# A change to a kernel

A Trainium2 kernel in Tile for eight cores. Each change is traced through the code before it is run; then its result is given, and at the end why.

## The inputs

From the reference program:

~~~python
kernel_name = 'mk_vit_tower_d1_tok_img768_r4_e8acd8'
~~~

The reference program's inputs, by name, type and shape, before any split over the cores:

~~~text
x: bfloat16 [64, 3, 224, 224]
L0_tok_freq_weight_h: bfloat16 [16]
L0_tok_freq_weight_w: bfloat16 [9]
L0_tok_proj_w: bfloat16 [192, 432]
L0_tok_proj_b: bfloat16 [192]
L0_tok_cls_token: bfloat16 [1, 1, 192]
L0_tok_position_embeddings: bfloat16 [1, 197, 192]
L0_attn_A_re: bfloat16 [192, 64]
L0_attn_A_im: bfloat16 [192, 64]
L0_attn_B_mat: bfloat16 [192, 64]
L0_attn_C_mat: bfloat16 [192, 64]
L0_attn_delta: bfloat16 [192]
L0_ffn_router_w: bfloat16 [192, 8]
L0_ffn_w_gate: bfloat16 [8, 192, 192]
L0_ffn_w_up: bfloat16 [8, 192, 192]
L0_ffn_w_down: bfloat16 [8, 192, 192]
L0_ffn_ws_gate: bfloat16 [192, 768]
L0_ffn_ws_up: bfloat16 [192, 768]
L0_ffn_ws_down: bfloat16 [768, 192]
L0_ffn_sg_w: bfloat16 [192, 1]
L0_ffn_sg_b: bfloat16 [1]
~~~

## The kernel

This version passes the check below.

~~~python
import math
import ml_dtypes
import numpy as np
from concourse import bass, mybir
from concourse.libnrt import PhysicalAddress, get_dma_mask_from_physical, logical_to_physical_core_id
BF = mybir.dt.bfloat16
F32 = mybir.dt.float32
I32 = mybir.dt.int32
U32 = mybir.dt.uint32
A = mybir.AluOpType
ACTF = mybir.ActivationFunctionType
CORES = ("core_a", "core_b", "hbm")
GROUPS = [list(range(8))]
NB = 8
NP = 99
D = 192
def input_shard_spec():
    return {
        "x": (CORES, None, None, None),
        "L0_attn_A_re": (CORES, None),
        "L0_attn_A_im": (CORES, None),
        "L0_attn_B_mat": (CORES, None),
        "L0_attn_C_mat": (CORES, None),
        "L0_attn_delta": (CORES,),
    }
def _bf(a):
    return np.ascontiguousarray(a).astype(ml_dtypes.bfloat16)
def _consts():
    n = 394
    c = {}
    l = 2 * np.arange(NP)[:, None] + np.arange(2)[None, :]
    valid = (l < 197).astype(np.float64)
    f = np.arange(198).reshape(2, NP)
    ang = 2 * np.pi * ((l[:, :, None, None] * f[None, None]) % n) / n
    co, si = np.cos(ang), np.sin(ang)
    si[:, :, 0, 0] = 0
    si[:, :, 1, NP - 1] = 0
    fw = np.concatenate([co, -si], axis=2) * valid[:, :, None, None]
    fw_ = fw.reshape(NP, -1)
    w = np.full((2, NP), 2.0 / n)
    w[0, 0] = w[1, NP - 1] = 1.0 / n
    ic = np.concatenate([co * w, -si * w], axis=2) * valid[:, :, None, None]
    c["fwic"] = _bf(np.concatenate([fw_, ic.transpose(3, 2, 1, 0).reshape(NP, -1)], axis=1))
    l2, l1 = np.arange(32)[:, None], np.arange(7)[None, :]
    lk = 32 * l1 + l2
    ang = 2 * np.pi * ((lk[:, :, None, None] * f[None, None]) % n) / n
    co, si = np.cos(ang), np.sin(ang)
    si[:, :, 0, 0] = 0
    si[:, :, 1, NP - 1] = 0
    kd = np.concatenate([co, -si], axis=2) * (lk < 197)[:, :, None, None]
    c["kd"] = _bf(np.tile(kd.reshape(32, -1), (2, 1)))
    kh, kw = np.arange(16)[:, None, None, None], np.arange(9)[None, :, None, None]
    ph, pw = np.arange(16)[None, None, :, None], np.arange(16)[None, None, None, :]
    g = np.cos(2 * np.pi * ((kh * ph + kw * pw) % 16) / 16) / 16
    g = g.reshape(2, 72, 256).transpose(1, 0, 2)
    c["g"] = np.ascontiguousarray(g.reshape(72, -1).astype(np.float32))
    sel = np.zeros((16, 3, 72))
    for a in range(8):
        for b in range(9):
            sel[a, 0, a * 9 + b] = 1
            sel[8 + a, 1, a * 9 + b] = 1
            sel[b, 2, a * 9 + b] = 1
    cb = np.zeros((128, 344))
    cb[:, 0:128] = np.eye(128)
    cb[0:16, 128:344] = sel.reshape(16, -1)
    c["cb"] = _bf(cb)
    lv = np.concatenate([np.arange(32), 32 * np.arange(7), 32 * np.arange(7), [1, 1]]).astype(np.float64)
    im = (np.arange(128) >= 64).astype(np.float64)[:, None]
    phs = np.concatenate(
        [
            np.broadcast_to(-0.25 * im, (128, 32)),
            np.broadcast_to(0.25 * im, (128, 7)),
            np.broadcast_to(0.25 + 0.25 * im, (128, 7)),
            np.zeros((128, 1)),
            np.full((128, 1), -0.25),
        ],
        axis=1,
    ) + 0.25
    c["lp"] = np.ascontiguousarray(
        np.concatenate(
            [np.broadcast_to(lv, (128, 48)), phs, np.broadcast_to(np.arange(8.0), (128, 8))], axis=1
        ).astype(np.float32)
    )
    c["z"] = np.zeros((1, 6144), dtype=ml_dtypes.bfloat16)
    return c
def kernel(tc, ins, outs):
    nc = tc.nc
    ins = {k: v[tuple(slice(None) for _ in v.shape)] for k, v in ins.items()}
    out = outs[0]
    V, S, T, Pq = nc.vector, nc.scalar, nc.tensor, nc.gpsimd
    con = {k: nc.inline_tensor(v, name=f"c_{k}") for k, v in _consts().items()}
    from contextlib import ExitStack
    with ExitStack() as es:
        cp = es.enter_context(tc.sbuf_pool(name="cp", bufs=1))
        wk = es.enter_context(tc.sbuf_pool(name="wk", bufs=2))
        pa = es.enter_context(tc.psum_pool(name="pa", bufs=2))
        psa = es.enter_context(tc.psum_pool(name="psa", bufs=4))
        psy = es.enter_context(tc.psum_pool(name="psy", bufs=1))
        early = ExitStack()
        ep = early.enter_context(tc.sbuf_pool(name="ep", bufs=1))
        x = ins["x"]
        nat = ep.tile([24, 4, 2, 64], BF, name="nat")
        xh = ep.tile([112, 3, 3584], BF, name="xh")
        cb = cp.tile([128, 344], BF, name="cb")
        dlt = ep.tile([128, 24], BF, name="dlt")
        lp = cp.tile([128, 104], F32, name="lp")
        def ld(eng, o, i):
            eng.dma_start(out=o, in_=i)
        def ldnat(eng, i):
            src = ins[("L0_attn_A_re", "L0_attn_A_im", "L0_attn_B_mat", "L0_attn_C_mat")[i]]
            ld(eng, nat[:, i], src.unsqueeze(1).broadcast_to([24, 2, 64]))
        warm = ep.tile([128, 1], F32, name="warm")
        nc.vector.memset(warm[:], 0.0)
        ldnat(nc.sync, 0)
        ldnat(nc.scalar, 1)
        ld(nc.sync, lp[:], con["lp"][:, :])
        ldnat(nc.scalar, 3)
        ldnat(nc.sync, 2)
        ld(nc.scalar, dlt[:], ins["L0_attn_delta"][:].partition_broadcast(128))
        ld(nc.sync, cb[:], con["cb"][:, :])
        for c in range(3):
            ld(nc.sync, xh[:, c, :], x[:, c].rearrange("b (n p) w -> b n (p w)", n=14))
        idn = cb[:, 0:128]
        sel = cb[0:16, 128:344].rearrange("p (a b) -> p a b", a=3)
        io8 = lp[0:NP, 96:104]
        pwn = ep.tile([96, 2, 432], BF, name="pwn")
        fwh = ep.tile([16, 2], BF, name="fwh")
        gm = ep.tile([72, 2, 256], F32, name="gm")
        nc.vector.memset(fwh[:], 0.0)
        ld(nc.gpsimd, pwn[:], ins["L0_tok_proj_w"].rearrange("(k p) f -> p k f", k=2))
        ld(nc.gpsimd, gm[:], con["g"][:, :].rearrange("p (a b) -> p a b", a=2))
        ld(nc.gpsimd, fwh[:, 0:1], ins["L0_tok_freq_weight_h"].unsqueeze(1))
        ld(nc.gpsimd, fwh[0:9, 1:2], ins["L0_tok_freq_weight_w"].unsqueeze(1))
        posb = cp.tile([NP, 2, D], F32, name="posb")
        posn = ep.tile([NP, 2, D], BF, name="posn")
        clsn = ep.tile([1, D], BF, name="clsn")
        pbb = ep.tile([NP, D], BF, name="pbb")
        pe = ins["L0_tok_position_embeddings"]
        V.memset(posn[:], 0.0)
        ld(nc.gpsimd, posn[0:98], pe[0, 0:196, :].rearrange("(p c) e -> p c e", c=2))
        ld(nc.gpsimd, posn[98:99, 0, :], pe[0, 196:197, :])
        ld(nc.gpsimd, clsn[:], ins["L0_tok_cls_token"][0])
        ld(nc.gpsimd, pbb[:], ins["L0_tok_proj_b"][:].partition_broadcast(NP))
        kd = ep.tile([64, 7, 4, NP], BF, name="kd")
        ld(nc.sync, kd[:], con["kd"][:, :].rearrange("p (a b c) -> p a b c", a=7, b=4))
        fwic = cp.tile([NP, 2, 792], BF, name="fwic")
        ld(nc.sync, fwic[:], con["fwic"][:, :].rearrange("p (a b) -> p a b", a=2))
        G = [cp.tile([NP, 8, 768], BF, name=f"G{j}") for j in range(4)]
        ld(nc.sync, G[1][:].rearrange("p a b -> p (a b)"), con["z"][0:1, :].broadcast_to([NP, 6144]))
        fw = fwic[:, 0].rearrange("p (a b c) -> p a b c", a=2, b=4)
        ic = fwic[:, 1].rearrange("p (a b c) -> p a b c", a=4, b=2)
        rw = cp.tile([128, 2, 9], BF, name="rw")
        V.memset(rw[:, 1, :], 0.0)
        sgb = cp.tile([NP, 1], BF, name="sgb")
        for r0, r1, k in ((0, 128, 0), (128, 192, 1)):
            ld(nc.sync, rw[0 : r1 - r0, k, 0:8], ins["L0_ffn_router_w"][r0:r1, :])
            ld(nc.sync, rw[0 : r1 - r0, k, 8:9], ins["L0_ffn_sg_w"][r0:r1, :])
        ld(nc.sync, sgb[:], ins["L0_ffn_sg_b"][:].partition_broadcast(NP))
        wsg = cp.tile([128, 768], BF, name="wsg")
        wsu = cp.tile([128, 768], BF, name="wsu")
        wsl = cp.tile([128, 768], BF, name="wsl")
        wsd = cp.tile([128, 6, D], BF, name="wsd")
        weg = cp.tile([128, 8, D], BF, name="weg")
        weu = cp.tile([128, 8, D], BF, name="weu")
        wel = cp.tile([128, 8, D], BF, name="wel")
        wed = cp.tile([128, 12, D], BF, name="wed")
        ld(nc.sync, wsl[0:64], ins["L0_ffn_ws_gate"][128:192, :])
        ld(nc.sync, wsl[64:128], ins["L0_ffn_ws_up"][128:192, :])
        ld(nc.sync, wsg[:], ins["L0_ffn_ws_gate"][0:128, :])
        ld(nc.sync, wsu[:], ins["L0_ffn_ws_up"][0:128, :])
        ld(nc.sync, wsd[:], ins["L0_ffn_ws_down"].rearrange("(m p) d -> p m d", p=128))
        every = cp.tile([NP, 8, 4, 24], BF, name="every")
        mine = ep.tile([NP, 4, 24], BF, name="mine")
        def tt(o, a, b, op, eng=V):
            eng.tensor_tensor(out=o, in0=a, in1=b, op=op)
        xt = cp.tile([128, 6, NB, 198], BF, name="xt")
        V.memset(xt[:, :, :, 0:1], 0.0)
        V.memset(xt[:, :, :, 197:198], 0.0)
        def reorder(c, eng):
            xr_ = ep.tile([112, 14, 256], BF, name="xr_", bufs=3)
            eng.tensor_copy(
                xr_[:].rearrange("p nw (ph pw) -> p nw ph pw", ph=16),
                xh[:, c, :].rearrange("p (ph nw pw) -> p nw ph pw", ph=16, nw=14),
            )
            return xr_
        def patch(c, xr_, n, eng):
            hh, wh = n // 2, n % 2
            tps = psa.tile([128, 7, 112], BF, name="ps")
            for nw in range(7):
                T.transpose(tps[:, nw, :], xr_[:, 7 * wh + nw, 128 * hh : 128 * hh + 128], idn[0:112, 0:112])
            dst = xt[:, 2 * c + hh, :, 1:197].rearrange("p b (h w) -> p b h w", w=14)[:, :, :, 7 * wh : 7 * wh + 7]
            sv = tps[:].rearrange("p w (b h) -> p b h w", b=8)
            if eng is S:
                S.copy(dst, sv)
            else:
                eng.tensor_copy(dst, sv)
        with tc.manual_schedule():
            tp = psa.tile([128, 4, 24], BF, name="ps")
            for i in range(4):
                T.transpose(tp[:, i, :], nat[:, i].rearrange("p a b -> p (a b)"), idn[0:24, 0:24])
            pr = ep.tile([128, 4, 24], F32, name="pr")
            V.tensor_copy(pr[:], tp[:])
            dl = ep.tile([128, 24], F32, name="dl")
            V.tensor_copy(dl[:], dlt[:])
            sm = ep.tile([128, 16, 24], F32, name="sm")
            are, aim, bm, cm = (pr[:, i, :] for i in range(4))
            dr, di = sm[:, 0], sm[:, 1]
            tt(dr, dl[:], are, A.mult)
            V.scalar_tensor_tensor(out=di, in0=dl[:], scalar=1.0 / (2 * math.pi), in1=aim, op0=A.mult, op1=A.mult)
            th = ep.tile([128, 24, 48], F32, name="th")
            t2 = ep.tile([128, 24, 48], F32, name="t2")
            sn = th
            ex = ep.tile([128, 24, 39], F32, name="ex")
            MAGIC = 12582912.0
            ND = 18
            def angle_steps(eng, d0, d1):
                n = d1 - d0
                o, o2 = th[:, d0:d1], t2[:, d0:d1]
                return [
                    lambda: tt(o, di[:, d0:d1].unsqueeze(2).broadcast_to([128, n, 48]), lp[:, 0:48].unsqueeze(1).broadcast_to([128, n, 48]), A.mult, eng),
                    lambda: tt(o, o, lp[:, 48:96].unsqueeze(1).broadcast_to([128, n, 48]), A.add, eng),
                    lambda: eng.tensor_scalar(out=o2, in0=o, scalar1=MAGIC, scalar2=MAGIC, op0=A.add, op1=A.subtract),
                    lambda: tt(o, o, o2, A.subtract, eng),
                ]
            S.activation(out=warm[:], in_=warm[:], func=ACTF.Exp)
            tt(ex[:], dr.unsqueeze(2).broadcast_to([128, 24, 39]), lp[:, 0:39].unsqueeze(1).broadcast_to([128, 24, 39]), A.mult)
            for f in angle_steps(Pq, ND, 24):
                f()
            pc = ep.tile([72, 3, 2, D], BF, name="pc")
            pps = []
            for hh in range(2):
                pp = psa.tile([72, 3, D], BF, name="ps")
                for c in range(3):
                    for e in range(2):
                        T.transpose(
                            pp[:, c, 96 * e : 96 * e + 96],
                            pwn[:, e, c * 144 + hh * 72 : c * 144 + hh * 72 + 72],
                            idn[0:96, 0:96],
                        )
                pps.append(pp)
            fps = psa.tile([72, 4], F32, name="ps")
            T.matmul(fps[:, 0:1], lhsT=sel[:, 0, :], rhs=fwh[:, 0:1], start=True, stop=True)
            T.matmul(fps[:, 1:2], lhsT=sel[:, 1, :], rhs=fwh[:, 0:1], start=True, stop=True)
            T.matmul(fps[:, 2:3], lhsT=sel[:, 2, :], rhs=fwh[:, 1:2], start=True, stop=True)
            def warm_pe(n):
                hot = psy.tile([128, 344], F32, name="y0")
                for _ in range(n):
                    T.matmul(hot[:], lhsT=idn, rhs=cb[:], start=True, stop=True)
            warm_pe(24)
            for hh in range(2):
                S.copy(pc[:, :, hh, :], pps[hh][:])
            fs = ep.tile([72, 4], F32, name="fs")
            gh = ep.tile([72, 2, 2, 256], BF, name="gh")
            V.tensor_copy(fs[:, 0:3], fps[:, 0:3])
            V.tensor_scalar(out=fs[:, 0:2], in0=fs[:, 0:2], scalar1=fs[:, 2:3], scalar2=None, op0=A.mult)
            for hh in range(2):
                S.activation(out=gh[:, 0, hh], in_=gm[:, hh], func=ACTF.Copy, scale=fs[:, hh : hh + 1])
            S.activation(out=ex[:], in_=ex[:], func=ACTF.Exp)
            S.activation(out=warm[:], in_=warm[:], func=ACTF.Silu)
            va = angle_steps(V, 0, ND)
            va[0]()
            va[1]()
            va[2]()
            va[3]()
            for hh in range(2):
                V.scalar_tensor_tensor(
                    out=gh[:, 1, hh], in0=gm[:, hh], scalar=fs[:, hh : hh + 1], in1=gh[:, 0, hh], op0=A.mult, op1=A.subtract
                )
            q, q2, w1, w2 = sm[:, 4], sm[:, 5], sm[:, 10], sm[:, 11]
            we = cp.tile([128, 6, D], BF, name="we")
            def weff(kc):
                wp = pa.tile([128, D], F32, name="pa")
                for n, (hh, s_) in enumerate(((0, 0), (0, 1), (1, 0), (1, 1))):
                    T.matmul(
                        wp[:],
                        lhsT=gh[:, s_, hh, 128 * (kc % 2) : 128 * (kc % 2) + 128],
                        rhs=pc[:, kc // 2, hh, :],
                        start=(n == 0),
                        stop=(n == 3),
                    )
                S.copy(we[:, kc, :], wp[:])
            S.activation(out=sn[:], in_=th[:], func=ACTF.Sin, scale=6.283185)
            tt(q, are, are, A.mult)
            tt(q2, aim, aim, A.mult)
            tt(q, q, q2, A.add)
            tt(q2, bm, cm, A.mult)
            V.reciprocal(q, q)
            tt(q, q, q2, A.mult)
            xr0 = reorder(0, Pq)
            xr1 = reorder(1, Pq)
            for kc in range(2):
                weff(kc)
            for n in range(4):
                patch(0, xr0, n, S)
            for kc in range(2, 6):
                weff(kc)
            e2 = ep.tile([128, 24, 32], F32, name="e2")
            xx = ep.tile([128, 24, 7], F32, name="xx")
            yy = ep.tile([128, 24, 7], F32, name="yy")
            ar, ai, cr, ci, u1, u2 = (sm[:, i] for i in (2, 3, 6, 7, 8, 9))
            tt(ar, ex[:, :, 1], sn[:, :, 46], A.mult)
            tt(ai, ex[:, :, 1], sn[:, :, 47], A.mult)
            tt(xx[:], ex[:, :, 32:39], sn[:, :, 32:39], A.mult)
            V.tensor_scalar(out=ar, in0=ar, scalar1=-1.0, scalar2=None, op0=A.add)
            tt(u2, ai, aim, A.mult)
            tt(w1, ai, are, A.mult)
            tt(yy[:], ex[:, :, 32:39], sn[:, :, 39:46], A.mult)
            tt(u1, ar, are, A.mult)
            tt(w2, ar, aim, A.mult)
            tt(u1, u1, u2, A.add)
            tt(w1, w1, w2, A.subtract)
            tt(e2[:, 0:12], ex[:, 0:12, 0:32], sn[:, 0:12, 0:32], A.mult)
            tt(cr, u1, q, A.mult)
            tt(ci, w1, q, A.mult)
            xr2 = reorder(2, V)
            tt(e2[:, 12:24], ex[:, 12:24, 0:32], sn[:, 12:24, 0:32], A.mult)
            tt(xx[:], xx[:], cr.unsqueeze(2).broadcast_to([128, 24, 7]), A.mult)
            tt(yy[:], yy[:], ci.unsqueeze(2).broadcast_to([128, 24, 7]), A.mult)
            tt(xx[:], xx[:], yy[:], A.add)
            for n in range(4):
                patch(2, xr2, n, V if n == 2 else S)
            for n in range(4):
                patch(1, xr1, n, S if n % 2 else V)
            mhalf = cp.tile([NP, 4], F32, name="mhalf")
            Pq.memset(mhalf[:], -0.5)
            def gz(j):
                Pq.memset(G[j][:].rearrange("p a b -> p (a b)").bitcast(U32), 0)
            tt(posb[:], posn[:], pbb[:].unsqueeze(1).broadcast_to([NP, 2, D]), A.add, Pq)
            tt(posb[0:1, 0, :], posn[0:1, 0, :], clsn[:], A.add, Pq)
            gz(0)
            zero = cp.tile([NP, 1], F32, name="zero")
            V.memset(zero[:], 0.0)
            kk = cp.tile([NP, 4, D], BF, name="kk")
            kp = pa.tile([32, 24, 7], F32, name="pa")
            ks = ep.tile([64, 24, 7], BF, name="ks")
            kf = pa.tile([NP, 4, 24], F32, name="pa")
            def kpow():
                for d in range(24):
                    T.matmul(kp[:, d, :], lhsT=e2[:, d, :], rhs=xx[:, d, :], start=True, stop=True)
                V.tensor_copy(ks[0:32], kp[:])
                tt(ks[32:64], kp[:], ks[0:32], A.subtract)
            def kspec():
                for q_ in range(4):
                    for l1 in range(7):
                        T.matmul(kf[:, q_, :], lhsT=kd[:, l1, q_, :], rhs=ks[:, :, l1], start=(l1 == 0), stop=(l1 == 6))
                V.tensor_copy(mine[:], kf[:])
            def spectrum():
                b0[LN1]()
                with tc.collective(replica_groups=GROUPS, shared_outs=[every[:]], sems=1) as cc:
                    (recv,) = cc.sems
                    cc.remote_dma_broadcast_einops(every[:], mine[:], remote_sem=recv, repeat="R p q f -> S p R q f")
                    cc.wait_inc(recv, 16, acquire=[every[:]])
                Pq.tensor_copy(kk[:].rearrange("p q (r f) -> p q r f", r=8), every[:].rearrange("p r q f -> p q r f"))
                nc.sync.dma_start(out=nc.dram_tensor("gate", [1, 8], BF)[:, :], in_=kk[0:1, 0, 0:8])
                gz(3)
            h = cp.tile([NP, 2, NB, D], F32, name="h")
            u = cp.tile([NP, 2, NB, D], BF, name="u")
            gd = nc.dram_tensor("gd", [4, 8, 396], BF)
            wef = [w[:].rearrange("p e h -> p (e h)") for w in (weg, weu, wel)]
            st_ = [{} for _ in range(4)]
            def stats(j, mv, groups):
                sts = []
                for c, bb in groups:
                    st = wk.tile([NP, 6], F32, name="st", bufs=4)
                    V.bn_stats(st[:], h[:, c, 2 * j + bb, :])
                    sts.append(st)
                for (c, bb), st in zip(groups, sts):
                    V.bn_aggr(mv[:, 2 * c + bb, :], st[:])
            def rstd(mv, need_nb):
                y = wk.tile([NP, 4], F32, name="ny")
                nb = wk.tile([NP, 4], F32, name="nb")
                v = wk.tile([NP, 4], F32, name="nv")
                Pq.tensor_scalar(out=v[:], in0=mv[:, :, 1], scalar1=1e-5, scalar2=None, op0=A.add)
                if need_nb:
                    Pq.tensor_scalar(out=nb[:], in0=mv[:, :, 0], scalar1=-1.0, scalar2=None, op0=A.mult)
                tt(y[:], v[:], mhalf[:], A.pow, Pq)
                if need_nb:
                    tt(nb[:], nb[:], y[:], A.mult, Pq)
                return y, nb
            def apply(j, ln, dst, i, eng):
                c, bb = i // 2, i % 2
                mv, (y, nb) = ln
                if eng is S:
                    S.activation(
                        out=dst, in_=h[:, c, 2 * j + bb, :], func=ACTF.Identity, scale=y[:, i : i + 1], bias=nb[:, i : i + 1]
                    )
                else:
                    eng.tensor_scalar(
                        out=dst, in0=h[:, c, 2 * j + bb, :], scalar1=mv[:, i, 0:1], scalar2=y[:, i : i + 1], op0=A.subtract, op1=A.mult
                    )
            def stage_a(j, pool, tag):
                d = st_[j]
                def tok(bb, kcs=tuple(range(6)), first=True, last=True):
                    b = 2 * j + bb
                    if first:
                        d["hp", bb] = (psy if pool is psy else pool).tile([NP, 2, D], F32, name=f"y{bb}" if pool is psy else tag)
                    hp = d["hp", bb]
                    for c in range(2):
                        for kc in kcs:
                            T.matmul(
                                hp[:, c, :],
                                lhsT=xt[:, kc, b, :].rearrange("p (l c) -> p c l", c=2)[:, c, :],
                                rhs=we[:, kc, :],
                                start=(first and c == 0 and kc == kcs[0]),
                                stop=(last and kc == kcs[-1]),
                                skip_group_check=True,
                            )
                    if j >= 2 and last:
                        S.copy(h[:, :, b, :], hp[:])
                def tev(bb):
                    hs = h[:, :, 2 * j + bb, :]
                    tt(hs, d["hp", bb][:], posb[:], A.add)
                    tstat(bb)
                def tadd(bb):
                    hs = h[:, :, 2 * j + bb, :]
                    tt(hs, hs, posb[:], A.add, Pq)
                def tstat(bb):
                    if bb == 0:
                        d["mv"] = wk.tile([NP, 4, 2], F32, name="mv")
                    stats(j, d["mv"], [(0, bb), (1, bb)])
                def ln1():
                    d["ln"] = (d["mv"], rstd(d["mv"], j > 0))
                def unorm(f):
                    for i in (2 * f, 2 * f + 1):
                        apply(j, d["ln"], u[:, i // 2, 2 * j + i % 2, :], i, S if j > 0 else V)
                def dft(f):
                    if f == 0:
                        d["uf"] = lpool.tile([NP, 4, 2, D], BF, name="uf", bufs=2)
                        d["yf"] = lpool.tile([NP, 4, 2, D], BF, name="yf", bufs=2)
                        d["tm"] = lpool.tile([NP, 4, 2, D], BF, name="tm", bufs=2)
                    for q_ in (f, 2 + f):
                        up = pool.tile([NP, 2, D], F32, name=tag)
                        for c in range(2):
                            T.matmul(up[:], lhsT=fw[:, c, q_, :], rhs=u[:, c, 2 * j : 2 * j + 2, :], start=(c == 0), stop=(c == 1))
                        S.copy(d["uf"][:, q_], up[:])
                def cmul(f):
                    m = V
                    uf, yf, tm = d["uf"], d["yf"], d["tm"]
                    def kb(i):
                        if j == 0:
                            return every[:, :, i, :].unsqueeze(1).broadcast_to([NP, 2, 8, 24])
                        return kk[:, i, :].unsqueeze(1).broadcast_to([NP, 2, D])
                    def v4(t):
                        return t.rearrange("p b (r f) -> p b r f", r=8) if j == 0 else t
                    e = V if j == 0 else Pq
                    tt(v4(yf[:, f]), v4(uf[:, f]), kb(f), A.mult, m)
                    tt(v4(tm[:, f]), v4(uf[:, 2 + f]), kb(2 + f), A.mult, m)
                    tt(v4(yf[:, 2 + f]), v4(uf[:, f]), kb(2 + f), A.mult, m)
                    tt(v4(tm[:, 2 + f]), v4(uf[:, 2 + f]), kb(f), A.mult, m)
                    tt(yf[:, f], yf[:, f], tm[:, f], A.subtract, V if f == 1 else e)
                    tt(yf[:, 2 + f], yf[:, 2 + f], tm[:, 2 + f], A.add, e)
                def inv(c):
                    if c == 0:
                        d["mv"] = wk.tile([NP, 4, 2], F32, name="mv")
                    yp = pool.tile([NP, 2, D], F32, name=tag)
                    for q_ in range(4):
                        T.matmul(yp[:], lhsT=ic[:, q_, c, :], rhs=d["yf"][:, q_], start=(q_ == 0), stop=(q_ == 3))
                    hs = h[:, c, 2 * j : 2 * j + 2, :]
                    tt(hs, hs, yp[:], A.add)
                    stats(j, d["mv"], [(c, 0), (c, 1)])
                def ln2():
                    d["ln"] = (d["mv"], rstd(d["mv"], j > 0))
                def xnorm(f):
                    if f == 0:
                        d["xn"] = lpool.tile([NP, 4, 256], BF, name="xn", bufs=2)
                    xn = d["xn"]
                    for i in (2 * f, 2 * f + 1):
                        apply(j, d["ln"], xn[:, 2 * (i % 2) + i // 2, 0:D], i, V if j == 0 or f == 1 else S)
                def xdup():
                    V.tensor_copy(d["xn"][:, :, D:256], d["xn"][:, :, 128:D])
                def xtr():
                    xp = pa.tile([128, 2, 4, 100], BF, name="pa")
                    for t in range(4):
                        for k in range(2):
                            T.transpose(xp[:, k, t, 0:NP], d["xn"][:, t, 128 * k : 128 * k + 128], idn[0:NP, 0:NP])
                    xnt = d["xnt"] = lpool.tile([128, 2, 4, NP], BF, name="xnt", bufs=4)
                    if j == 0:
                        V.tensor_copy(xnt[:], xp[:, :, :, 0:NP])
                    else:
                        S.copy(xnt[:], xp[:, :, :, 0:NP])
                def router():
                    xnt = d["xnt"]
                    lg = pa.tile([NP, 4, 9], F32, name="pa")
                    for t in range(4):
                        for k in range(2):
                            T.matmul(lg[:, t, :], lhsT=xnt[:, k, t, :], rhs=rw[:, k, :], start=(k == 0), stop=(k == 1))
                    L = wk.tile([NP, 4, 9], F32, name="L")
                    V.tensor_copy(L[:], lg[:])
                    m8 = wk.tile([NP, 4, 8], F32, name="m8")
                    i8 = wk.tile([NP, 4, 8], U32, name="i8")
                    for t in range(4):
                        V.max(m8[:, t, :], L[:, t, 0:8])
                    th2 = d["th2"] = wk.tile([NP, 4, 2], F32, name="th2")
                    tt(th2[:, :, 0], m8[:, :, 0], m8[:, :, 1], A.subtract)
                    tt(th2[:, :, 1], L[:, :, 8], sgb[:].broadcast_to([NP, 4]), A.add)
                    S.activation(out=th2[:], in_=th2[:], func=ACTF.Tanh, scale=0.5)
                    for t in range(4):
                        V.max_index(i8[:, t, :], m8[:, t, :], L[:, t, 0:8])
                    fi = wk.tile([NP, 4, 2], F32, name="fi")
                    V.tensor_copy(fi[:], i8[:, :, 0:2])
                    oh = d["oh"] = wk.tile([NP, 2, 4, 8], F32, name="oh")
                    for s_ in range(2):
                        tt(oh[:, s_], io8.unsqueeze(1).broadcast_to([NP, 4, 8]), fi[:, :, s_ : s_ + 1].broadcast_to([NP, 4, 8]), A.is_equal)
                def gates():
                    th2, oh = d["th2"], d["oh"]
                    al = d["al"] = lpool.tile([NP, 4, 6], F32, name="al", bufs=4)
                    Pq.tensor_scalar(out=al[:, :, 2], in0=th2[:, :, 0], scalar1=1.0, scalar2=None, op0=A.add)
                    Pq.tensor_scalar(out=al[:, :, 3], in0=th2[:, :, 0], scalar1=-1.0, scalar2=1.0, op0=A.mult, op1=A.add)
                    V.tensor_scalar(out=al[:, :, 4], in0=th2[:, :, 1], scalar1=1.0, scalar2=2e-6, op0=A.add, op1=A.max)
                    V.reciprocal(al[:, :, 5], al[:, :, 4])
                    V.tensor_scalar(out=al[:, :, 1], in0=al[:, :, 5], scalar1=-0.5, scalar2=None, op0=A.add)
                    V.tensor_scalar(out=al[:, :, 0], in0=al[:, :, 4], scalar1=0.5, scalar2=None, op0=A.mult)
                    for s_ in (2, 3):
                        tt(al[:, :, s_], al[:, :, s_], al[:, :, 1], A.mult, Pq)
                    for s_ in range(2):
                        tt(oh[:, s_], oh[:, s_], al[:, :, 2 + s_ : 3 + s_].broadcast_to([NP, 4, 8]), A.mult, Pq)
                    g9 = d["g9"] = wk.tile([NP, 4, 8], BF, name="g9")
                    tt(g9[:], oh[:, 0], oh[:, 1], A.add, Pq)
                def gsend():
                    gp = pa.tile([8, 4, 100], BF, name="pa")
                    for t in range(4):
                        T.transpose(gp[:, t, 0:NP], d["g9"][:, t, :], idn[0:NP, 0:NP])
                    gt = wk.tile([8, 396], BF, name="gt")
                    S.copy(gt[:].rearrange("p (a b) -> p a b", a=4), gp[:, :, 0:NP])
                    nc.sync.dma_start(out=gd[j], in_=gt[:])
                def gload():
                    def grow(e, np_=128):
                        return bass.AP(tensor=gd, offset=(j * 8 + e) * 396, ap=[[0, np_], [1, 396]])
                    gb = d["gb"] = []
                    for a_ in range(4):
                        g3 = lpool.tile([128, 3, 396], BF, name=f"gb{a_}", bufs=2)
                        nc.sync.dma_start(out=g3[:, 0], in_=grow(2 * a_))
                        nc.sync.dma_start(out=g3[0:64, 1], in_=grow(2 * a_, 64))
                        nc.sync.dma_start(out=g3[64:128, 1], in_=grow(2 * a_ + 1, 64))
                        nc.sync.dma_start(out=g3[:, 2], in_=grow(2 * a_ + 1))
                        gb.append(g3)
                return [
                    lambda: tok(0), lambda: tok(1), ln1, lambda: unorm(0), lambda: dft(0),
                    lambda: dft(1), lambda: cmul(1), lambda: inv(0), lambda: inv(1),
                    ln2, lambda: xnorm(0), xtr, router, gates, gsend, gload,
                    lambda: tstat(0), lambda: tstat(1), lambda: tev(0), lambda: tev(1), lambda: tadd(0), lambda: tadd(1), lambda: cmul(0), xdup, lambda: unorm(1), lambda: xnorm(1), tok,
                ]
            LAG = 3
            wsw = [wsg[:], wsu[:], wsl[:]]
            SH = [(wsw, wsd, (m,), 0, 0, 4, m == 0, False) for m in range(6)]
            def experts(t0, t1):
                k = 4 // (t1 - t0)
                return [(wef, wed, tuple(range(m, m + k)), 1, t0, t1, False, m + k == 12) for m in range(0, 12, k)]
            pend = []
            hold = [0]
            yt = {}
            outs_ = {}
            def up_pair(j, pair):
                d = st_[j]
                xr = d["xnt"][:].rearrange("p k t l -> p k (t l)")
                gu = [(psa.tile([128, 396], F32, name="ps"), psa.tile([128, 396], F32, name="ps")) for _ in pair]
                def full(i):
                    w, _, ms, _, t0, t1 = pair[i][:6]
                    n = 99 * (t1 - t0)
                    for g in range(2):
                        for mi, m in enumerate(ms):
                            T.matmul(
                                gu[i][g][:, n * mi : n * mi + n], lhsT=w[g][:, 128 * m : 128 * m + 128],
                                rhs=xr[:, 0, 99 * t0 : 99 * t1], start=(i == 0 and mi == 0), stop=(i == 1), skip_group_check=True,
                            )
                def half(i):
                    w, _, ms, _, t0, t1 = pair[i][:6]
                    n = 99 * (t1 - t0)
                    for mi, m in enumerate(ms):
                        for g in range(2):
                            r = slice(64 * g, 64 * g + 64)
                            T.matmul(
                                gu[i][g][:, n * mi : n * mi + n], lhsT=w[2][r, 128 * m : 128 * m + 128],
                                rhs=xr[r, 1, 99 * t0 : 99 * t1], start=(i == 1 and mi == 0), stop=(i == 0), skip_group_check=True,
                            )
                full(0)
                half(0)
                half(1)
                full(1)
                for i, ent in enumerate(pair):
                    w, wd, ms, ph, t0, t1, first, last = ent
                    gp_, up_ = gu[i]
                    sg = lpool.tile([128, 396], BF, name="sg", bufs=3)
                    S.activation(out=sg[:], in_=gp_[:], func=ACTF.Silu)
                    hd = lpool.tile([128, 396], BF, name="hd", bufs=8)
                    tt(hd[:], up_[:], sg[:], A.mult)
                    pend.append([j, ent, hd, ph == 0])
            def gate_all():
                for it in pend:
                    j, ent, hd, done = it
                    if done:
                        continue
                    w, wd, ms, ph, t0, t1, first, last = ent
                    hg = lpool.tile([128, 396], BF, name="hg", bufs=8)
                    on_v = (ms[0] // len(ms)) % 3 == 1 or (j == 3 and t0 == 2)
                    k = len(ms)
                    n = 396 // k
                    for mi, m in enumerate(ms):
                        g3 = st_[j]["gb"][m // 3][:, m % 3, 99 * t0 : 99 * t1]
                        tt(hg[:, n * mi : n * mi + n], hd[:, n * mi : n * mi + n], g3, A.mult, V if on_v else Pq)
                    it[2:] = [hg, True]
            def down_part():
                j, ent, hd, _ = pend.pop(0)
                w, wd, ms, ph, t0, t1, first, last = ent
                bs = range(t0 // 2, t1 // 2)
                if first:
                    yt[0] = {b: psy.tile([NP, 2, D], F32, name=f"y{b}") for b in bs}
                yp = yt[0]
                for mi, m in enumerate(ms):
                    for t in range(t0, t1):
                        o_ = 99 * ((t1 - t0) * mi + t - t0)
                        T.matmul(
                            yp[t // 2][:, t % 2, :],
                            lhsT=hd[:, o_ : o_ + 99],
                            rhs=wd[:, m, :],
                            start=(first and mi == 0 and t % 2 == 0),
                            stop=(last and m == ms[-1]),
                            skip_group_check=True,
                        )
                if last:
                    for b in bs:
                        o = lpool.tile([NP, 2, D], BF, name="o", bufs=8)
                        for c in range(2):
                            t = 2 * b + c
                            V.scalar_tensor_tensor(
                                out=o[:, c], in0=yp[b][:, c], scalar=st_[j]["al"][:, t, 0:1], in1=h[:, c, 2 * j + b, :], op0=A.mult, op1=A.add
                            )
                        outs_[j, b] = o
                return last
            def drain(limit):
                if hold[0]:
                    hold[0] -= 1
                    return
                n = 0
                while len(pend) > limit and n < 2 and pend[0][3]:
                    n += 1
                    jd, nd = pend[0][0], pend[0][1][4]
                    if down_part():
                        hold[0] = 1
                        return
            def send(cc, j, bs, si):
                for arm in tc.SwitchCoreId([mybir.EngineType.Pool], n=128):
                    rank = arm.logical % 8
                    root = arm.logical - rank
                    if rank == 0:
                        if si == 0:
                            cc.wait_entry_barrier(synchronizes=[g[:] for g in G])
                        n = 0
                        for r in range(1, 8):
                            m = get_dma_mask_from_physical(logical_to_physical_core_id(root + r), int(arm))
                            n += bin(m).count("1") * len(bs)
                        cc.wait_inc(cc.sems[si], n, acquire=[G[j][:, :, 384 * bs[0] : 384 * bs[-1] + 384]])
                    else:
                        dst = logical_to_physical_core_id(root)
                        pad = PhysicalAddress.from_phys(dst)
                        m = get_dma_mask_from_physical(int(arm), dst)
                        for b in bs:
                            cc.remote_dma(
                                G[j][:, rank, 384 * b : 384 * b + 384],
                                outs_[j, b][:].rearrange("p c e -> p (c e)"),
                                remote_sem=cc.sems[si],
                                pid=pad.pnc,
                                routing_id=pad.rid,
                                dma_engine_mask=m,
                            )
                for b in bs:
                    ov = out[:, :, :].rearrange("(r b) l e -> b r l e", b=NB)[2 * j + b]
                    o = outs_[j, b]
                    eng = nc.sync
                    eng.dma_start(out=ov[0, 0:196].rearrange("(p c) e -> p (c e)", c=2), in_=o[0:98].rearrange("p c e -> p (c e)"))
                    eng.dma_start(out=ov[0, 196:197], in_=o[98:99, 0])
                    eng.dma_start(
                        out=ov[1:8, 0:196].rearrange("r (p c) e -> p r (c e)", c=2), in_=G[j][0:98, 1:8, 384 * b : 384 * b + 384]
                    )
                    eng.dma_start(out=ov[1:8, 196:197].rearrange("r l e -> l r e"), in_=G[j][98:99, 1:8, 384 * b : 384 * b + 192])
            a = [stage_a(0, psa, "ps")] + [stage_a(j, pa, "pa") for j in range(1, 4)]
            b0, b1 = stage_a(0, psa, "ps"), stage_a(1, psa, "ps")
            TOK0, TOK1, LN1, UN, DFT0, DFT1, CM1, INV0, INV1, LN2, XN, XT, RT, GT, GS, GL, TS0, TS1, TE0, TE1, TA0, TA1, CM0, XD, UN1, XN1, TOKF = range(27)
            bt = stage_a(0, psy, "")[TOKF]
            bt(0, (0, 1, 4, 5), True, False)
            bt(1, (0, 1, 4, 5), True, False)
            bt(0, (2, 3), False, True)
            bt(1, (2, 3), False, True)
            S.copy(G[2][:].rearrange("p a b -> p (a b)").bitcast(F32), zero[:].broadcast_to([NP, 3072]))
            b0[TE0]()
            kpow()
            b0[TE1]()
            kspec()
            spectrum()
            early.close()
            lpool = es.enter_context(tc.sbuf_pool(name="late", bufs=1, reuse_waits="tile"))
            with tc.collective(replica_groups=GROUPS, shared_outs=[g[:] for g in G], sems=5) as cc:
                def run(st, *ks):
                    for k in ks:
                        st[k]()
                run(b1, TOK0, TE0, TOK1)
                run(a[2], TOK0)
                run(b0, UN, UN1, DFT0)
                run(b1, TE1, LN1)
                warm_pe(3)
                for i, nm in enumerate(("L0_ffn_w_gate", "L0_ffn_w_up")):
                    ld(nc.sync, wel[64 * i : 64 * i + 64], ins[nm][:, 128:192, :].rearrange("e p h -> p e h"))
                    ld(nc.sync, (weg, weu)[i][:], ins[nm][:, 0:128, :].rearrange("e p h -> p e h"))
                ld(nc.sync, wed[:], ins["L0_ffn_w_down"].rearrange("e h d -> (e h) d").rearrange("(m p) d -> p m d", p=128))
                run(b0, DFT1, CM0)
                run(a[2], TOK1)
                run(b1, UN, UN1)
                warm_pe(7)
                run(b0, CM1)
                run(b0, INV0, INV1, LN2)
                run(b1, DFT0)
                run(a[3], TOK0, TOK1)
                warm_pe(2)
                run(b1, CM0)
                run(b0, XN, XN1, XD)
                run(b1, DFT1)
                warm_pe(4)
                run(b0, XT)
                warm_pe(4)
                at = {
                    TS0: (-5, 1), TS1: (-4, 1), LN1: (-4, 2), UN: (-2, 1), UN1: (-1, 1), DFT0: (0, 3), DFT1: (1, 1), CM0: (2, 1), CM1: (3, 1),
                    INV0: (4, 2), INV1: (5, 1), LN2: (5, 2), XN: (7, 1), XN1: (7, 2), XD: (7, 3), XT: (8, 1), RT: (9, 0), GT: (9, 1), GS: (10, 3), GL: (10, 3),
                }
                at1 = {
                    INV0: (2, 1), INV1: (3, 1), LN2: (3, 2), XN: (5, 1), XN1: (5, 2), XD: (5, 3), XT: (6, 1), RT: (7, 1), GT: (7, 2), GS: (9, 1), GL: (9, 1),
                }
                slots, sent = {}, []
                for st, k, sl in (
                    (b0, RT, (0, 0)), (b0, GT, (0, 1)), (b0, GS, (2, 1)), (b0, GL, (2, 1)), (a[1], CM1, (1, 1)),
                    (a[2], TA0, (1, 2)), (a[2], TA1, (2, 2)), (a[3], TA0, (9, 2)), (a[3], TA1, (10, 2)),
                ):
                    slots.setdefault(sl, []).append(st[k])
                for jn in (1, 2, 3):
                    for k, (p_, w_) in (at1 if jn == 1 else at).items():
                        slots.setdefault((9 * (jn - 1) + p_, w_), []).append(a[jn][k])
                for j in range(4):
                    ents = SH + (experts(0, 4) if j < 3 else experts(0, 2) + experts(2, 4))
                    for n in range(0, 18, 2):
                        def place(w_):
                            for f in slots.get((9 * j + n // 2, w_), []):
                                f()
                        place(0)
                        up_pair(j, ents[n : n + 2])
                        gp0 = (4, 3, 4, 4)[j]
                        if n // 2 > gp0 or (n // 2 == gp0 and j == 1):
                            gate_all()
                        place(1)
                        for i in range(2):
                            drain(LAG + 1 - i)
                            place(2 + i)
                        if n // 2 == gp0:
                            gate_all()
                        if j > 0 and n == 4:
                            send(cc, j - 1, (0, 1), j - 1)
                        if (3, 0) in outs_ and not sent:
                            sent.append(send(cc, 3, (0,), 3))
                while pend:
                    drain(0)
                send(cc, 3, (1,), 4)
~~~

## The check

Each version is built for the chip and then run in the instruction-level simulator with its race detector on. The run must end, and the outputs must be finite and agree with the reference within bounds. A version can fail by a data race, a semaphore race, a deadlock, NaN or inf, wrong values, a read of memory that it has not written, or a refusal by the build. The simulator fills memory that was never written with NaN and refuses most reads of bytes that still belong to an earlier tile. Tile gives a tile its slot at its first write; tiles of one tag take their slots in the order in which the code first writes them, while other ready work may be reordered; a deadlock over slots is found when the kernel is built. The race detector takes semaphore waits and drains, with what follows from them, as order. Queue order serves between TensorE's matmuls and transposes, except in the row-tile case below; on another engine it does not order a compute instruction's write after an earlier compute instruction's read, whatever the distance. It also counts as data races, when nothing orders them, two engines on one PSUM bank and 32-partition quadrant, reads included; two matmuls from different row tiles of one tiling mode into one bank and quadrant; and two Pool instructions in which different Q7 cores both read or both write the same 16 partitions, the cores being counted from each operand's start partition. A wait on an engine's compute instruction covers its earlier compute instructions. Most reads of SBUF or PSUM bytes last written under another tensor's name are refused, padding included.

## Change 1, to the kernel above

~~~diff
--- before.py
+++ after.py
@@ -345,14 +345,12 @@
                         T.matmul(kf[:, q_, :], lhsT=kd[:, l1, q_, :], rhs=ks[:, :, l1], start=(l1 == 0), stop=(l1 == 6))
                 V.tensor_copy(mine[:], kf[:])
             def spectrum():
-                b0[LN1]()
                 with tc.collective(replica_groups=GROUPS, shared_outs=[every[:]], sems=1) as cc:
                     (recv,) = cc.sems
                     cc.remote_dma_broadcast_einops(every[:], mine[:], remote_sem=recv, repeat="R p q f -> S p R q f")
                     cc.wait_inc(recv, 16, acquire=[every[:]])
                 Pq.tensor_copy(kk[:].rearrange("p q (r f) -> p q r f", r=8), every[:].rearrange("p r q f -> p q r f"))
                 nc.sync.dma_start(out=nc.dram_tensor("gate", [1, 8], BF)[:, :], in_=kk[0:1, 0, 0:8])
-                gz(3)
             h = cp.tile([NP, 2, NB, D], F32, name="h")
             u = cp.tile([NP, 2, NB, D], BF, name="u")
             gd = nc.dram_tensor("gd", [4, 8, 396], BF)
@@ -405,7 +403,7 @@
                                 stop=(last and kc == kcs[-1]),
                                 skip_group_check=True,
                             )
-                    if j >= 2 and last:
+                    if (j >= 2 or (j == 1 and bb == 1)) and last:
                         S.copy(h[:, :, b, :], hp[:])
                 def tev(bb):
                     hs = h[:, :, 2 * j + bb, :]
@@ -676,42 +674,41 @@
             a = [stage_a(0, psa, "ps")] + [stage_a(j, pa, "pa") for j in range(1, 4)]
             b0, b1 = stage_a(0, psa, "ps"), stage_a(1, psa, "ps")
             TOK0, TOK1, LN1, UN, DFT0, DFT1, CM1, INV0, INV1, LN2, XN, XT, RT, GT, GS, GL, TS0, TS1, TE0, TE1, TA0, TA1, CM0, XD, UN1, XN1, TOKF = range(27)
+            def run(st, *ks):
+                for k in ks:
+                    st[k]()
             bt = stage_a(0, psy, "")[TOKF]
             bt(0, (0, 1, 4, 5), True, False)
             bt(1, (0, 1, 4, 5), True, False)
             bt(0, (2, 3), False, True)
             bt(1, (2, 3), False, True)
             S.copy(G[2][:].rearrange("p a b -> p (a b)").bitcast(F32), zero[:].broadcast_to([NP, 3072]))
+            S.copy(G[3][:].rearrange("p a b -> p (a b)").bitcast(F32), zero[:].broadcast_to([NP, 3072]))
             b0[TE0]()
+            b0[TE1]()
             kpow()
-            b0[TE1]()
+            b1[TOK0]()
+            run(b0, LN1, UN, UN1)
             kspec()
             spectrum()
             early.close()
             lpool = es.enter_context(tc.sbuf_pool(name="late", bufs=1, reuse_waits="tile"))
             with tc.collective(replica_groups=GROUPS, shared_outs=[g[:] for g in G], sems=5) as cc:
-                def run(st, *ks):
-                    for k in ks:
-                        st[k]()
-                run(b1, TOK0, TE0, TOK1)
-                run(a[2], TOK0)
-                run(b0, UN, UN1, DFT0)
-                run(b1, TE1, LN1)
-                warm_pe(3)
                 for i, nm in enumerate(("L0_ffn_w_gate", "L0_ffn_w_up")):
                     ld(nc.sync, wel[64 * i : 64 * i + 64], ins[nm][:, 128:192, :].rearrange("e p h -> p e h"))
                     ld(nc.sync, (weg, weu)[i][:], ins[nm][:, 0:128, :].rearrange("e p h -> p e h"))
                 ld(nc.sync, wed[:], ins["L0_ffn_w_down"].rearrange("e h d -> (e h) d").rearrange("(m p) d -> p m d", p=128))
-                run(b0, DFT1, CM0)
+                run(b0, DFT0, DFT1)
+                run(b1, TE0, TOK1, TA1)
+                run(a[2], TOK0)
+                run(b0, CM0, CM1)
+                run(b1, TS1)
+                warm_pe(3)
+                run(b0, INV0, INV1, LN2)
+                run(b1, LN1, UN, UN1)
                 run(a[2], TOK1)
-                run(b1, UN, UN1)
-                warm_pe(7)
-                run(b0, CM1)
-                run(b0, INV0, INV1, LN2)
-                run(b1, DFT0)
                 run(a[3], TOK0, TOK1)
-                warm_pe(2)
-                run(b1, CM0)
+                run(b1, DFT0, CM0)
                 run(b0, XN, XN1, XD)
                 run(b1, DFT1)
                 warm_pe(4)
~~~

### Trace

1. Hunks in order.
 - `spectrum()` loses `b0[LN1]()` (wk tags `ny`, `nv`) and `gz(3)` (Pool memset of G[3]).
 - `tok`: for j=1, bb=1 the last call now also runs `S.copy(h[:, :, b, :], hp[:])`, b=3. It touches one "ps" bank and h.
 - `run` is defined earlier. `S.copy(G[3]...)` is added after the G[2] one. b0 TE1 moves before `kpow`; b1 TOK0 and b0 LN1, UN, UN1 move before `kspec`, so u is first written before `early.close()`.
 - In the second collective, the expert weight loads come first. Then: DFT0, DFT1; b1 TE0, TOK1, TA1; a[2] TOK0; b0 CM0, CM1; b1 TS1; b0 INV0, INV1, LN2; b1 LN1, UN, UN1; the remaining TOKs; b1 DFT0, CM0. b1's TE1 and two `warm_pe` calls are gone.

2. G[3]. Is it still zero before remote data lands? The new line views [99, 8, 768] bf16 as 3072 fp32 columns and copies `zero[:].broadcast_to([NP, 3072])`. `zero` is filled by `V.memset(zero[:], 0.0)` before this point, and bits of fp32 0.0 are two bf16 zeros. Source and destination are SBUF, legal on ScalarE. The tile is written under its own name before `with tc.collective(... shared_outs=[g[:] for g in G]`. The receiver still runs `cc.wait_entry_barrier(synchronizes=[g[:] for g in G])`, which names G[3] whichever engine zeroed it. On ranks other than 0 the output DMA reads these zeros as before.

3. b0's LN1. `rstd` reads `mhalf` and `mv`. `Pq.memset(mhalf[:], -0.5)` precedes it, and TE0 and TE1 fill mv entries 0, 2 and 1, 3. Both now come before `kpow`, so all four are there. The need_nb argument is j > 0, false here, so `nb` is never written and takes no slot. UN and UN1 at j=0 go to V with `mv` and `y`; nb is not read.

4. Does the move close a cycle with the first collective? Pool runs rstd, then the broadcast, then the wait on `recv`. V runs UN, UN1 (needing rstd), the kp copies (issued earlier), then `V.tensor_copy(mine[:], kf[:])`. The broadcast needs `mine`; rstd needs only bn results. Every dependence points to something issued earlier, so no ring forms.

5. Batch 3, the path that changed. Formerly TE1 did hp+posb on V and then the statistics. Now TOK1's 12 matmuls end, S copies hp (fp32, [99, 2, 192], 1536 B, one bank) into h[:, :, 3], then `tadd(1)` does `tt(hs, hs, posb[:], A.add, Pq)`, then `tstat(1)`. posb enters exactly once, since TE1 is no longer called for b1. Batch 2 keeps TE0, and the condition `j == 1 and bb == 1` leaves its TOK0 without the copy. The a[1] object never runs a tok, so nothing copies twice. Pool operands are all SBUF, starting at partition 0: each Q7 core stays within its own 16 partitions. The S write, Pool read-write and V read are all on tile h, for which Tile inserts the semaphores.

6. Is `mv` for j=1 present when TS1 uses it? `tstat(0)` inside TE0 creates it; TE0 comes before TS1, and LN1 for b1 follows TS1. All four entries are written.

7. wk slots, two per tag. mv: A = b0 TE0, B = b1 TE0, C = b0 INV0, D = a[1] INV0. C needs A gone; A's last reader is b0 UN1, issued long before. D needs B gone; B's reader is b1's rstd. `ny`: b0 LN1, b0 LN2, b1 LN1. The third reuses the first, whose readers UN and UN1 are done; b0 LN2's y lives until XN1 in the other slot. The next, a[1] LN2, follows XN1. `st` has four and is used two at a time.

8. "ps" slots, four. b1's hp0 is held from before `kspec` until b1 TE0, which is written after DFT0 and DFT1. Those need four banks between them. Could the fourth DFT matmul wait for ever? hp0 occupies one; q=0, 2 and 1 take three; q=3 needs one back. If it takes a freed bank, the `S.copy` of q=0 supplies it. If it had to take hp0's bank, it would wait for TE0 on V, and ahead of TE0 on V lie only UN, UN1 and the `mine` copy, none needing DFT1. Neither reading gives a circle. After that TOK1 takes one, freed by S, and INV0 and INV1 take two.

9. pa slots: kp and kf are released by V copies before a[2] TOK0; each later TOK in pa is released by its own `S.copy`. psy: y0 and y1 are read by TE0 and TE1 before `warm_pe(3)` rewrites y0, and Tile orders that write after the read.

10. Is u's earlier first write a space problem? cp adds up to about 118.6 KB, ep to about 79.2 KB, wk to a few KB: near 202 KB against about 208 KiB, even if all live together. The margin is over 5 KiB.

11. The late pool: tiles are first written in the order uf, yf and tm for j=0, then uf, yf, tm for j=1, then xn. `dft` is the first user and still runs after `lpool` exists; UN writes only u, in cp. No ep tile is read after `early.close()` by the moved calls.

12. `every` is read by b0 CM0 and CM1 after `cc.wait_inc(recv, 16, acquire=[every[:]])`. b1 CM0 reads kk, written by Pool before. CM0 and CM1 both follow DFT0 and DFT1, so all four uf quarters exist; INV reads all four yf quarters after both. For j=1, DFT1 precedes the a[1] CM1 placed at (1, 1).

13. Weight loads. They sit on sync after the `gate` DMA as before and write wel, weg, weu and wed, which nothing reads until the experts. Dropping `warm_pe` only changes the PE's clock, not data.

14. Weighing up: no certain fault and no ordering left open. The riskiest new access is the h[:, :, 3] chain over ScalarE, Pool and V; `run(b1, TE0, TOK1, TA1)` followed by `run(b1, TS1)` closes it, since the producers are written in order on one tracked tile. The second is hp0 held across DFT, closed by TE0's independence from DFT1. The forecast is that the version passes.

Verdict before the run: it passes the check (chance of passing: 88 in 100).

### Result

The version passed the check.

## Why change 1 passed

A near version failed with a data race:

~~~text
concourse.bass_interp.WorkerRaceCondition: Worker process crashed during simulation: 1 (exit code 1)
Worker 1 raised bass_rust.RaceCondition: Multi-core race on G3_153: prior op issued by core 0, current op issued by core 2 (detected on core 0)
WRITE(G3_153) without proper synchronization with prior op WRITE(G3_153) which is core 0 Pool instruction #28, but this WRITE is only synchronized with core 0 Pool instructions through #25.
Prior Instruction I-649 :  PL Memset wait:S[DMAHOSTGEN2_88]>=16 out=[dt.uint32@G3_153_set:[[3072, 99], [1, 3072]]] mode=Const constant=0  update:S[Pool_88]++1 layer=timed_kernel
[cut]
~~~

From that version to this one:

~~~diff
--- before.py
+++ after.py
@@ -684,4 +684,5 @@
             bt(1, (2, 3), False, True)
             S.copy(G[2][:].rearrange("p a b -> p (a b)").bitcast(F32), zero[:].broadcast_to([NP, 3072]))
+            S.copy(G[3][:].rearrange("p a b -> p (a b)").bitcast(F32), zero[:].broadcast_to([NP, 3072]))
             b0[TE0]()
             b0[TE1]()
@@ -701,5 +702,4 @@
                 run(b1, TE0, TOK1, TA1)
                 run(a[2], TOK0)
-                gz(3)
                 run(b0, CM0, CM1)
                 run(b1, TS1)
~~~

The easiest place to break was the zeroing of G[3], which leaves `spectrum()`. G[3] is written from other cores: in `send`, each rank other than 0 pushes its output into rank 0's `G[j]`. The remote writer must therefore be ordered after core 0's zeroing.

This version does the zeroing with `S.copy(G[3]...)` before `with tc.collective(replica_groups=GROUPS, shared_outs=[g[:] for g in G], sems=5)`. The earlier passing kernel had `gz(3)` at the end of `spectrum()`, also before that collective.

The near version instead had `gz(3)` inside the body, after `run(a[2], TOK0)`. Its message names a write issued by core 2 into `G3_153`. That write is synchronized with core 0 Pool instructions only through #25, while the memset is Pool instruction #28. The rule shown by the message is that a remote write needs an order after the owner's own write.

Likely the order a peer obtains is taken as core 0 enters the collective, so a later write to a shared output is outside it. The code behind the entry barrier is not printed. `wait_entry_barrier(synchronizes=[g[:] for g in G])` lists G[3] in the printed kernel, and no diff line touches it, so listing alone did not save the near version.

On a chip. No chip run of this version is shown, and a pass in the simulator leaves that open.

The trace in hindsight. Step 2 decided it, with "The tile is written under its own name before `with tc.collective`". Its further support, that the barrier "names G[3] whichever engine zeroed it", does not protect by itself, since the near version left that line alone and raced. It rested on barrier code that is not printed.

Step 4 is false in "then the wait on `recv`": `cc.wait_inc` by default executes nothing and does not hold Pool. Later accesses to `every[:]` wait. The absence of a cycle still stands.

Step 14 misplaced the risk with "The riskiest new access is the h[:, :, 3] chain": the near version's run shows a fault at G[3], and none is reported at h.

Recounted sums hold: cp 118,570 B, ep 79,232 B. The pass settles, for the simulator, the doubts on slots and on hp0 held across DFT.

To carry over. When the zeroing of a buffer that other cores write is moved, check that it still stands before the collective that lists the buffer in `shared_outs`. A local write inside the body can be unordered with the peers' remote writes.
